# A change to a kernel

A Trainium2 kernel in Tile. Each change is traced through the code before it is run; then its result is given, and at the end why.

## The inputs

From the reference program:

~~~python
kernel_name = 'mk_prb_d2_jaxref_r8_2dc23b'
~~~

The reference program's inputs, by name, type and shape:

~~~text
L0_attn_x: float32 [4, 1024, 128]
L0_attn_Wq: float32 [128, 128]
L0_attn_bq: float32 [128]
L0_attn_Wkv: float32 [16, 128]
L0_attn_bkv: float32 [16]
L0_attn_Wo: float32 [128, 128]
L0_attn_bo: float32 [128]
L0_ffn_q_w: float32 [1024, 128]
L0_ffn_k_w: float32 [1024, 128]
L0_ffn_v_w: float32 [64, 128, 128]
L0_ffn_o_w: float32 [64, 128, 128]
L0_ffn_sel_v_w: float32 [64, 128]
L0_ffn_sel_o_w: float32 [64, 128]
L0_ffn_route_scale: float32 [1]
L1_attn_Wq: float32 [128, 128]
L1_attn_bq: float32 [128]
L1_attn_Wk: float32 [128, 128]
L1_attn_bk: float32 [128]
L1_attn_Wv: float32 [128, 128]
L1_attn_bv: float32 [128]
L1_attn_Wo: float32 [128, 128]
L1_attn_bo: float32 [128]
L1_attn_proj: float32 [16, 64, 8]
L1_ffn_gate_w: float32 [128, 8]
L1_ffn_gate_b: float32 [8]
L1_ffn_w1: float32 [8, 128, 512]
L1_ffn_b1: float32 [8, 512]
L1_ffn_w2: float32 [8, 512, 128]
L1_ffn_b2: float32 [8, 128]
L1_ffn_ws1: float32 [128, 512]
L1_ffn_bs1: float32 [512]
L1_ffn_ws2: float32 [512, 128]
L1_ffn_bs2: float32 [128]
~~~

## The kernel

This version passes the check below. Parts that the changes do not touch are left out, as marked.

~~~python
from contextlib import ExitStack
import concourse.bass as bass
import concourse.tile as tile
from concourse import bass_isa, mybir
from concourse.bass import ds, ts
from concourse.masks import make_identity, make_upper_triangular
from concourse._compat import with_exitstack
F32 = mybir.dt.float32
I32 = mybir.dt.int32
BF16 = mybir.dt.bfloat16
AF = mybir.ActivationFunctionType
ALU = mybir.AluOpType
AX = mybir.AxisListType
PSUM = bass.MemoryType.PSUM
P = 128
B, T, D = 4, 1024, 128
NT = T // P
EPS_LN = 1e-5
NH, HD = 16, 8
NG = NH // 4
NPART = 3
NPAIR = NPART * NPART * HD
NSTACK = NPAIR + NPART
SCALING = HD ** -0.5
SH, SE = 8, 8
SSCALE = P ** -0.5
FJ = 64
FNORM = HD ** -0.25
FRATIO = FJ ** -0.5
EPS_FEAT, EPS_DEN = 1e-4, 1e-2
ME, MH = 8, 512
MHC = MH // P
TC = 512
MB = 256
SLOTS = B * T
NBLK = 2 * SLOTS // MB + ME - 1
PER = SLOTS // MB
ROW = D + 2
def bcast(ap, n):
    ap = ap.unsqueeze(len(ap.shape))
    return ap.to_broadcast(list(ap.shape[:-1]) + [n])
@with_exitstack
def two_layers(ctx: ExitStack, tc: tile.TileContext, a: dict, out: bass.AP):
    nc = tc.nc
    const = ctx.enter_context(tc.tile_pool(name="const", bufs=1))
    banks = ctx.enter_context(tc.tile_pool(name="banks", bufs=8, space=PSUM))
    rt = ctx.enter_context(tc.tile_pool(name="rt", bufs=1))
    ctx.enter_context(tc.manual_schedule(engines={mybir.EngineType.PE}))
    def small(name):
        return banks.tile([P, 512], F32, tag="small", name=name)
    accum = small
    def fixed(shape, name):
        return const.tile(shape, F32, tag=name, name=name)
    x = [fixed([P, NT, D], f"x{b}") for b in range(B)]
    def load_x(b):
        nc.sync.dma_start(x[b], a["x"][b].rearrange("(n p) d -> p n d", p=P))
    load_x(0)
    ident = fixed([P, P], "ident")
    make_identity(nc, ident)
    identb = const.tile([P, P], BF16, tag="identb", name="identb")
    nc.vector.tensor_copy(identb, ident)
    eps_ln = fixed([P, 1], "eps_ln")
    nc.gpsimd.memset(eps_ln, EPS_LN)
    first = fixed([P, SE], "first")
    for e in range(SE):
        nc.gpsimd.memset(first[:, e : e + 1], float(SE - e))
    sel = fixed([P, 2 * SH * SE], "sel")
    nc.sync.dma_start(sel[:, 0 : SH * SE], a["sel_vT"])
    nc.sync.dma_start(sel[:, SH * SE :], a["sel_oT"])
    rs = fixed([P, 1], "rs")
    nc.sync.dma_start(rs, a["route_scale"].unsqueeze(0).to_broadcast([P, 1]))
    wq0 = fixed([P, D], "wq0")
    nc.sync.dma_start(wq0, a["Wq0T"])
    bq0 = fixed([P, 1], "bq0")
    for g in range(NG):
        nc.sync.dma_start(
            bq0[ts(g, 4 * HD), :], a["bq0"][:, :, g].rearrange("i d -> (i d)").unsqueeze(1)
        )
    wk0 = fixed([P, NSTACK], "wk0")
    nc.gpsimd.memset(wk0[:, NPAIR:], 0.0)
    nc.sync.dma_start(
        wk0[:, 0:NPAIR].rearrange("e (r d) -> e r d", d=HD),
        a["Wkv0T"][:, 0:HD].unsqueeze(1).to_broadcast([P, NPAIR // HD, HD]),
    )
    bk0 = fixed([NSTACK, 1], "bk0")
    nc.gpsimd.memset(bk0, 1.0)
    keep = fixed([NSTACK, 2], "keep")
    nc.gpsimd.memset(keep, 0.0)
    minus1 = fixed([P, HD], "minus1")
    nc.gpsimd.memset(minus1, -1.0)
    for i in range(NPART):
        for j in range(NPART):
            r = 24 * i + HD * j
            nc.sync.dma_start(bk0[r : r + HD, :], a["bkv0"][0:HD].unsqueeze(1))
            for k in range(j):
                nc.sync.dma_start(keep[r : r + HD, k : k + 1], minus1[0:HD, 0:1])
    wv0 = fixed([P, HD], "wv0")
    nc.sync.dma_start(wv0, a["Wkv0T"][:, HD : 2 * HD])
    bv0 = fixed([P, HD], "bv0")
    nc.sync.dma_start(bv0, a["bkv0"][HD : 2 * HD].unsqueeze(0).to_broadcast([P, HD]))
    wo0 = fixed([P, D], "wo0")
    nc.sync.dma_start(wo0, a["Wo0T"])
    bo0 = fixed([P, D], "bo0")
    nc.sync.dma_start(bo0, a["bo0"].unsqueeze(0).to_broadcast([P, D]))
    xnT = [fixed([P, T], f"xnT{b}") for b in range(B)]
    gw = fixed([P, ME], "gw")
    gb = fixed([P, ME], "gb")
    NB = ME + 2
    comb = fixed([P, B, NT, NB], "comb")
    nc.gpsimd.memset(comb[:, :, :, ME:NB], 1.0)
    share = fixed([P, 2, B, NT], "share")
    before_me = fixed([P, P], "before_me")
    make_upper_triangular(nc, before_me, 1.0, diag=False)
    all_ones = fixed([P, P], "all_ones")
    nc.gpsimd.memset(all_ones, 1.0)
    begin = fixed([P, ME], "begin")
    nc.vector.tensor_scalar(begin, first, -float(SLOTS), float(SLOTS * SE), ALU.mult, ALU.add)
    filled = fixed([P, ME], "filled")
    nc.vector.tensor_copy(filled, begin)
    hbm = ctx.enter_context(tc.tile_pool(name="hbm", bufs=1, space=bass.MemoryType.DRAM))
    sorted_x = hbm.tile([ME * SLOTS + MB, ROW], F32, tag="sorted_x", name="sorted_x")
    sums = [hbm.tile([B * T + P, D], F32, tag=f"sum{q}", name=f"sum{q}") for q in range(2)]
    token = const.tile([P, B * NT + 1], I32, tag="token", name="token")
    nc.gpsimd.iota(token, pattern=[[P, B * NT + 1]], base=0, channel_multiplier=1)
    moments = {}
    def layernorm(layer, b, pool):
        mv = rt.tile([P, NT, 2], F32, tag="mv", name=f"mv{layer}_{b}")
        for n in range(NT):
            st = pool.tile([P, 6], F32, tag="st", name=f"st{layer}_{b}_{n}", bufs=2)
            nc.vector.bn_stats(st, x[b][:, n, :])
            nc.vector.bn_aggr(mv[:, n, :], st)
            if n % 2:
                yield
        rstd = rt.tile([P, NT], F32, tag="rstd", name=f"rstd{layer}_{b}")
        nc.scalar.activation(rstd, mv[:, :, 1], AF.Sqrt, bias=eps_ln)
        nc.vector.reciprocal(rstd, rstd)
        moments[b] = mv, rstd
        for q in range(NT // 4):
            xn = pool.tile([P, 4, D], F32, tag="xn", name=f"xn{layer}_{b}_{q}")
            for c in range(4):
                n = 4 * q + c
                nc.vector.tensor_scalar(
                    xn[:, c, :], x[b][:, n, :], mv[:, n, 0:1], rstd[:, n : n + 1],
                    ALU.subtract, ALU.mult,
                )
            yield
            pt = small(f"lnT{layer}_{b}_{q}")
            for c in range(4):
                nc.tensor.transpose(pt[:, ts(c, P)], xn[:, c, :], ident)
            nc.scalar.copy(xnT[b][:, ts(q, 512)], pt)
            yield
    def top_two(pool, v, groups, low, name, found, ohs=(None, None)):
        def new(n, shape):
            return pool.tile(shape, F32, tag="top_" + n, name=f"{name}_{n}")
        full = [P, groups, SE]
        fb = first.unsqueeze(1).to_broadcast(full)
        for k in range(2):
            m = new(f"m{k}", [P, groups])
            oh = new(f"oh{k}", full) if ohs[k] is None else ohs[k]
            r = new("r", [P, groups])
            nc.vector.tensor_reduce(m, v, axis=AX.X, op=ALU.max)
            nc.vector.tensor_tensor(oh, v, bcast(m, SE), ALU.is_equal)
            nc.vector.tensor_tensor(oh, oh, fb, ALU.mult)
            nc.vector.tensor_reduce(r, oh, axis=AX.X, op=ALU.max)
            nc.vector.tensor_tensor(oh, oh, bcast(r, SE), ALU.is_equal)
            if k == 0:
                nc.vector.scalar_tensor_tensor(v, oh, low, v, ALU.mult, ALU.add)
            found += [m, oh]
            yield
    def weigh(dst, oh0, w0, oh1, w1):
        nc.gpsimd.tensor_tensor(oh0, oh0, bcast(w0, SE), ALU.mult)
        nc.gpsimd.tensor_tensor(oh1, oh1, bcast(w1, SE), ALU.mult)
        nc.gpsimd.tensor_tensor(dst, oh0, oh1, ALU.add)
    def router(b):
        pl = small(f"router{b}")
        for n in range(NT):
            nc.tensor.matmul(
                pl[:, ts(n, ME)], lhsT=xnT[b][:, ts(n, P)], rhs=gw, start=True, stop=True
            )
        lg = rt.tile([P, NT, ME], F32, tag="lg", name=f"lg{b}")
        nc.vector.tensor_tensor(
            lg, pl[:, 0 : NT * ME].rearrange("p (n e) -> p n e", e=ME),
            gb.unsqueeze(1).to_broadcast([P, NT, ME]), ALU.add,
        )
        found = []
        yield from top_two(rt, lg, NT, -1e30, f"r{b}", found)
        m0, oh0, m1, oh1 = found
        mask = rt.tile([P, NT, ME], F32, tag="mask", name=f"mask{b}")
        nc.vector.tensor_tensor(mask, oh0, oh1, ALU.add)
        yield
        pc = small(f"before{b}")
        for k, m in enumerate((before_me, all_ones)):
            nc.tensor.matmul(
                pc[:, ts(k, NT * ME)], lhsT=m, rhs=mask.rearrange("p n e -> p (n e)"),
                start=True, stop=True,
            )
        pcv = pc[:, 0 : 2 * NT * ME].rearrange("p (k n e) -> p k n e", k=2, n=NT)
        for n in range(NT):
            nc.vector.tensor_tensor(mask[:, n, :], pcv[:, 0, n, :], filled, ALU.add)
            nc.vector.tensor_tensor(filled, pcv[:, 1, n, :], filled, ALU.add)
        slot = rt.tile([P, 2, NT], F32, tag="slot", name=f"slot{b}")
        for k, oh in enumerate((oh0, oh1)):
            to = rt.tile([P, NT, ME], F32, tag="to", name=f"to{b}_{k}")
            nc.vector.tensor_tensor(to, oh, mask, ALU.mult)
            nc.vector.tensor_reduce(slot[:, k, :], to, axis=AX.X, op=ALU.add)
        at_slot = rt.tile([P, 2, NT], I32, tag="at_slot", name=f"at_slot{b}")
        nc.vector.tensor_copy(at_slot, slot)
        ex = rt.tile([P, NT], F32, tag="ex", name=f"ex{b}")
        nc.vector.tensor_tensor(ex, m1, m0, ALU.subtract)
        nc.scalar.activation(ex, ex, AF.Exp)
        nc.vector.tensor_scalar(m0, ex, 1.0, None, ALU.add)
        nc.vector.reciprocal(share[:, 0, b, :], m0)
        nc.vector.tensor_tensor(share[:, 1, b, :], ex, share[:, 0, b, :], ALU.mult)
        weigh(comb[:, b, :, 0:ME], oh0, share[:, 0, b, :], oh1, share[:, 1, b, :])
        yield
        mv, rstd = moments[b]
        for n in range(NT):
            for k in range(2):
                xn = rt.tile([P, ROW], F32, tag="xslot", name=f"xslot{b}_{n}_{k}", bufs=2)
                nc.vector.tensor_scalar(
                    xn[:, 0:D], x[b][:, n, :], mv[:, n, 0:1], rstd[:, n : n + 1],
                    ALU.subtract, ALU.mult,
                )
                i = b * NT + n
                nc.gpsimd.tensor_copy(xn[:, D : D + 1].bitcast(I32), token[:, i : i + 1])
                nc.gpsimd.tensor_copy(xn[:, D + 1 : ROW], share[:, k, b, n : n + 1])
                nc.gpsimd.indirect_dma_start(
                    out=sorted_x[:, :],
                    out_offset=bass.IndirectOffsetOnAxis(ap=at_slot[:, k, n : n + 1], axis=0),
                    in_=xn[:, :], in_offset=None,
                )
            if n % 2:
                yield
    with ExitStack() as l0:
        pre = l0.enter_context(tc.tile_pool(name="pre0", bufs=1))
        wst = l0.enter_context(tc.tile_pool(name="wst", bufs=2))
        sw = l0.enter_context(tc.tile_pool(name="sw", bufs=2))
        at = l0.enter_context(tc.tile_pool(name="at", bufs=2))
        dram = l0.enter_context(tc.tile_pool(name="dram", bufs=2, space=bass.MemoryType.DRAM))
        def switch_gates(b):
            pr = sw.tile([P, NT, 2 * SH * SE], F32, tag="ps", name=f"pr{b}")
# ... lines 242 to 257 left out
            gates[b] = pre.tile([P, NT, 2 * SH * SE], F32, tag="gates", name=f"gates{b}", bufs=2)
            to = gates[b].rearrange("p n (g e) -> p (n g) e", e=SE)
            oh1 = sw.tile([P, SE, P], F32, tag="gs", name=f"g_oh1{b}", bufs=3)
# ... lines 261 to 263 left out
            den = pre.tile([P, ng], F32, tag="den", name=f"den{b}")
# ... lines 265 to 277 left out
        def mqa_prepare(b):
            qf = at.tile([P, T], F32, tag="f0", name=f"qf0_{b}", bufs=1)
# ... lines 280 to 288 left out
            qd = dram.tile([NPART, P, T], BF16, tag="qd0", name=f"qd0_{b}")
            for i in range(NPART):
                if i > 0:
                    nc.vector.tensor_tensor(qf, qf, qp, ALU.subtract)
                qp = at.tile([P, T], BF16, tag="qp0", name=f"qp0_{b}_{i}")
# ... lines 294 to 296 left out
            kf = at.tile([P, T], F32, tag="f0", name=f"kf0_{b}", bufs=1)[0:NSTACK, :]
            ks = at.tile([NSTACK, T], BF16, tag="ks0", name=f"ks0_{b}")
# ... lines 299 to 314 left out
            va = at.tile([P, NT, 32], F32, tag="va0", name=f"va0_{b}")
# ... lines 316 to 326 left out
            ob = at.tile([64, NH, NH, HD], F32, tag="ob0", name=f"ob0_{b}", bufs=1)
# ... lines 328 to 330 left out
        def mqa_load(b, g):
            qd = state[b][0]
            qs = at.tile([NSTACK, 4, T], BF16, tag="qs0", name=f"qs0_{b}_{g}", bufs=3)
            for i in range(NPART):
                for j in range(NPART):
                    r = 24 * i + HD * j
                    nc.sync.dma_start(
                        qs[r : r + HD],
                        qd[i, ts(g, 4 * HD), :].rearrange("(h d) t -> d h t", d=HD),
                    )
            queries[b, g] = qs
        def mqa_maxima(b, g):
            ks = state[b][1]
            qs = queries[b, g]
            nm = at.tile([P, 4, NT], F32, tag="nm0", name=f"nm0_{b}_{g}")
            halves = at.tile([P, 4, NT, 2], F32, tag="nmh0", name=f"nmh0_{b}_{g}")
# ... lines 347 to 361 left out
            nmp = at.tile([P, NT, NPART, 4], BF16, tag="nmp0", name=f"nmp0_{b}_{g}")
# ... lines 363 to 369 left out
            nmT = at.tile([NPART * 4, T], BF16, tag="nmT0", name=f"nmT0_{b}_{g}", bufs=1)
# ... lines 371 to 381 left out
        def mqa_values(b, g):
            _, ks, va, ob = state[b]
            qs = queries.pop((b, g))
            yield
            for c in range(2):
                ov = accum(f"ov{b}_{g}_{c}")
                ready = []
                def weigh_values():
                    for kt, pTs in ready:
                        for i, pT in enumerate(pTs):
                            nc.tensor.matmul(
                                ov[32 * i : 32 * i + 32, :], lhsT=va[:, kt, :], rhs=pT,
                                start=(kt == 0), stop=(kt == NT - 1),
                            )
                    ready.clear()
                for kt in range(NT):
                    pTs = []
                    for i in range(4):
# ... lines 400 to 404 left out
                        pT = at.tile(
# ... lines 406 to 416 left out
                os_ = at.tile([P, 512], F32, tag="os0", name=f"os0_{b}_{g}_{c}", bufs=1)
# ... lines 418 to 423 left out
                rc = at.tile([P, 4, 4], F32, tag="rc0", name=f"rc0_{b}_{g}_{c}")
                nc.vector.reciprocal(rc, pv[:, :, :, HD])
                for s in range(2):
                    rows = slice(64 * s, 64 * s + 64)
                    to = ob[:, ts(g, 4), ts(c, 8), :].rearrange("u i (k s) d -> u s k i d", s=2)
                    nc.vector.tensor_tensor(
                        to[:, s], pv[rows, :, :, 0:HD], bcast(rc[rows], HD), ALU.mult
                    )
        def mqa_out(b):
            ob = state.pop(b)[3]
            yield
            aT = at.tile([P, 64, NH], F32, tag="f0", name=f"aT0_{b}", bufs=1)
# ... lines 436 to 448 left out
            for q in range(2):
                po = small(f"o0p{b}_{q}")
                for c in range(4):
                    nc.tensor.matmul(
                        po[:, ts(c, P)], lhsT=aTf[:, ts(4 * q + c, P)], rhs=wo0,
                        start=True, stop=True,
                    )
                xs = x[b][:, ts(q, 4), :].rearrange("p n d -> p (n d)")
                nc.vector.tensor_tensor(xs, xs, po, ALU.add)
                yield
            if b == 0:
                nc.sync.dma_start(gw, a["gate_w"])
                nc.sync.dma_start(gb, a["gate_b"].unsqueeze(0).to_broadcast([P, ME]))
                empty = sw.tile([P, SE, P], F32, tag="gs", name="empty", bufs=3)
                empty = empty.rearrange("p e d -> p (e d)")[:, 0:ROW]
                nc.gpsimd.memset(empty, 0.0)
                for to in sums:
                    n = B * NT + 1
                    nc.sync.dma_start(
                        to.rearrange("(n p) d -> p n d", p=P),
                        empty[:, 0:D].unsqueeze(1).to_broadcast([P, n, D]),
                    )
                full = sw.tile([P, SE, P], F32, tag="gs", name="nobody", bufs=3)
                nobody = full.rearrange("p e d -> p (e d)")[:, 0:ROW]
                nc.gpsimd.memset(nobody, 0.0)
                nc.gpsimd.tensor_copy(
                    nobody[:, D : D + 1].bitcast(I32), token[:, B * NT : B * NT + 1]
                )
                n = (ME * SLOTS + MB) // P
                nc.sync.dma_start(
                    sorted_x.rearrange("(n p) d -> p n d", p=P),
                    nobody.unsqueeze(1).to_broadcast([P, n, ROW]),
                )
            yield from layernorm(1, b, pre)
            yield from router(b)
        def first_attention():
            groups = [(b, g) for b in range(B) for g in range(NG)]
            for r in range(len(groups) + 1):
                sub = []
                if r > 1 and groups[r - 2][1] == NG - 1:
                    sub.append(mqa_out(groups[r - 2][0]))
                if r > 0:
                    sub.append(mqa_values(*groups[r - 1]))
                if r < len(groups):
                    b, g = groups[r]
                    if g == NG - 1 and b + 1 < B:
                        while b + 1 not in rows:
                            yield
                        sub.append(mqa_prepare(b + 1))
                    elif g < NG - 1:
                        mqa_load(b, g + 1)
                    sub.append(mqa_maxima(b, g))
                while sub:
                    for it in list(sub):
                        if next(it, sub) is sub:
                            sub.remove(it)
                    yield
            yield from mqa_out(B - 1)
        gates = {}
        qkm = pre.tile([P, SH, P], F32, tag="qkm", name="qkm")
        unit = {}
        def switch_load(u):
            b, h = divmod(u, SH)
            vw = wst.tile([P, SE, P], F32, tag="vw", name=f"vw{u}")
            ow = wst.tile([P, SE, P], F32, tag="ow", name=f"ow{u}")
            if b == 0:
                qk = wst.tile([P, 2, P], F32, tag="qk", name=f"qk{u}")
                nc.sync.dma_start(qk[:, 0, :], a["q_wT"][:, ts(h, P)])
                nc.sync.dma_start(qk[:, 1, :], a["k_wT"][:, ts(h, P)])
                unit[u, "qk"] = qk
            nc.sync.dma_start(vw, a["v_w"][ts(h, SE)].rearrange("e d p -> d e p"))
            nc.sync.dma_start(ow, a["o_w"][ts(h, SE)].rearrange("e p d -> p e d"))
            unit[u, "w"] = vw.rearrange("d e p -> d (e p)"), ow.rearrange("p e d -> p (e d)")
        def switch_scores(u):
            if (u, "qk") not in unit:
                return
            qk = unit.pop((u, "qk"))
            pt = small(f"qkT{u}")
            for j in range(2):
                nc.tensor.transpose(pt[:, ts(j, P)], qk[:, j, :], ident)
            qkT = sw.tile([P, 512], F32, tag="cTs", name=f"qkT{u}")
# ... lines 530 to 534 left out
            )
            nc.vector.tensor_scalar(qkm[:, u, :], pa[:, 0:P], SSCALE, None, ALU.mult)
        def switch_queries(u):
            b, h = divmod(u, SH)
            qT = sw.tile([P, T], F32, tag="qTs", name=f"qTs{u}")
            for c in range(2):
                ps = small(f"qks{u}_{c}")
                nc.tensor.matmul(
                    ps, lhsT=qkm[:, h, :], rhs=xnT[b][:, ts(c, 512)], start=True, stop=True
                )
                nc.scalar.copy(qT[:, ts(c, 512)], ps)
            unit[u, "q"] = qT
        def add_experts(g):
            nc.gpsimd.tensor_tensor(g[:, 0:4, :], g[:, 0:4, :], g[:, 4:8, :], ALU.add)
            nc.gpsimd.tensor_tensor(g[:, 0:2, :], g[:, 0:2, :], g[:, 2:4, :], ALU.add)
        def switch_values(u, n):
            b, h = divmod(u, SH)
            if n == 0:
                unit[u, "v"] = sw.tile([P, NT, P], F32, tag="vs", name=f"vs{u}")
            v = unit[u, "v"]
            g = sw.tile([P, SE, P], F32, tag="gs", name=f"gv{u}_{n}", bufs=3)
            for c in range(2):
# ... lines 557 to 561 left out
                nc.vector.tensor_tensor(
                    g[:, ts(c, 4), :], pv.rearrange("p (e c) -> p e c", e=4),
                    bcast(gates[b][:, n, ds(h * SE + 4 * c, 4)], P), ALU.mult,
                )
            add_experts(g)
            nc.gpsimd.tensor_tensor(v[:, n, :], g[:, 0, :], g[:, 1, :], ALU.add)
        def switch_softmax(u, n):
            b, h = divmod(u, SH)
            qT = unit[u, "q"]
            p = sw.tile([P, T], F32, tag="ps", name=f"ps{u}_{n}")
# ... lines 572 to 577 left out
            nm = sw.tile([P, 1], F32, tag="nms", name=f"nms{u}_{n}")
            nc.vector.tensor_reduce(nm, p, axis=AX.X, op=ALU.max, negate=True)
            sm = sw.tile([P, 1], F32, tag="sms", name=f"sms{u}_{n}", bufs=2 * NT)
            nc.scalar.activation(p, p, AF.Exp, bias=nm, accum_out=sm)
            unit[u, "p", n], unit[u, "sum", n] = p, sm
        def switch_transpose(u, n):
            qg, qt = divmod(n, 4)
            if qt == 0:
                unit[u, "pT", qg] = sw.tile(
                    [P, NT, 512], F32, tag="pTs", name=f"pTs{u}_{qg}", bufs=1
                )
            p, pT = unit.pop((u, "p", n)), unit[u, "pT", qg]
            for k4 in range(2):
                pt = small(f"pTp{u}_{n}_{k4}")
# ... lines 592 to 595 left out
                if k4 == 0:
                    nc.vector.tensor_copy(dst, src)
                else:
                    nc.scalar.copy(dst, src)
        def switch_context(u, qg):
            pT, v = unit.pop((u, "pT", qg)), unit[u, "v"]
            cp = accum(f"cp{u}_{qg}")
            for kt in range(NT):
                nc.tensor.matmul(
                    cp, lhsT=v[:, kt, :], rhs=pT[:, kt, :],
                    start=(kt == 0), stop=(kt == NT - 1),
                )
            cT = sw.tile([P, 512], F32, tag="cTs", name=f"cTs{u}_{qg}")
            nc.scalar.copy(cT, cp)
            unit[u, "c", qg] = cT
        def switch_output(u, n):
            b, h = divmod(u, SH)
            qg, qt = divmod(n, 4)
            cT, sm = unit[u, "c", qg], unit.pop((u, "sum", n))
            nc.vector.reciprocal(sm, sm)
            go = sw.tile([P, SE], F32, tag="go", name=f"go{u}_{n}")
            nc.vector.tensor_scalar(
                go, gates[b][:, n, ds((SH + h) * SE, SE)], sm, None, ALU.mult
            )
            g = sw.tile([P, SE, P], F32, tag="gs", name=f"g_o{u}_{n}", bufs=3)
# ... lines 621 to 633 left out
        U = SH * B
        weights = (3.2, 2.2, 2.2, 1.8, 3.2, 2.2, 2.2, 1.8)
        steps0 = (NG * B + 1) * 38
        PACE = [w * steps0 / ((U - 0.5) * sum(weights)) for w in weights]
        LATER = {5: (4,), 6: (5,), 7: (6, 7)}
        VALUES = {1: (0,), 2: (1,), 3: (2, 3), **LATER}
        def run(it):
            for _ in it:
                pass
        def row_ahead(b):
            yield from layernorm(0, b, pre)
            rows.add(b)
            yield from switch_gates(b)
        rows = set()
        switch_load(0)
        run(layernorm(0, 0, pre))
        gates_0 = switch_gates(0)
        run(switch_scores(0))
        switch_queries(0)
        prepared = mqa_prepare(0)
        next(prepared)
        for b in range(1, B):
            load_x(b)
        steps = first_attention()
        credit = 0.0
        aside = None
        for u in range(U + 1):
            b, h = divmod(u, SH)
            for n in range(NT):
                def attend(share):
                    nonlocal credit
                    credit += share * PACE[n]
                    while credit >= 1.0:
                        credit -= 1.0
                        if next(steps, steps) is steps:
                            credit = -1e9
                if u == 0 and n < 4:
                    next(gates_0, None)
                    next(gates_0, None)
                    next(prepared, None)
                    next(prepared, None)
                    if n == 3:
                        run(gates_0)
                        run(prepared)
                if u == 0 and n == 0:
                    switch_load(1)
                elif n == 5 and u + 2 < U and u > 0 or u == 0 and n == 7:
                    switch_load(u + 2 if u else 2)
                if u < U:
                    switch_softmax(u, n)
                if u > 0 or n >= 4:
                    attend(0.4)
                if n > 0 and u < U:
                    switch_transpose(u, n - 1)
                elif n == 0 and u > 0:
                    switch_transpose(u - 1, NT - 1)
                if u > 0 and 1 <= n <= 3:
                    switch_output(u - 1, n + 3)
                    if n == 3:
                        switch_output(u - 1, NT - 1)
                elif u < U and n >= 5:
                    switch_output(u, n - 5)
                    if n == 7:
                        switch_output(u, 3)
                if u > 0 or n >= 4:
                    attend(0.3)
                if h == SH - 3 and n == 0 and b + 1 < B:
                    aside = row_ahead(b + 1)
                if aside is not None and next(aside, aside) is aside:
                    aside = None
                if u == 0:
                    if n == 3:
                        for i in range(NT):
                            switch_values(0, i)
                if u + 1 < U:
                    for i in ({4: range(4), **LATER} if u == 0 else VALUES).get(n, ()):
                        switch_values(u + 1, i)
                if n == 4 and u < U:
                    switch_context(u, 0)
                elif n == 0 and u > 0:
                    switch_context(u - 1, 1)
                if n == 5 and u + 1 < U:
                    scores = switch_scores(u + 1)
                if n in (5, 6) and u + 1 < U:
                    next(scores, None)
                if n == 7 and u + 1 < U:
                    switch_queries(u + 1)
                if u > 0 or n >= 4:
                    attend(0.3)
        run(steps)
    ctx.enter_context(
        tc.manual_schedule(engines={mybir.EngineType.PE, mybir.EngineType.SP})
    )
    fw = ctx.enter_context(tc.tile_pool(name="fw", bufs=1))
    fa = ctx.enter_context(tc.tile_pool(name="fa", bufs=1))
    ff = ctx.enter_context(tc.tile_pool(name="ff", bufs=2))
    nd = ctx.enter_context(tc.tile_pool(name="nd", bufs=2, space=bass.MemoryType.DRAM))
    def late(shape, name):
        return fw.tile(shape, F32, tag=name, name=name)
    w1a, bqk1 = {}, {}
    for n, bn in (("Wk1T", "bk1"), ("Wq1T", "bq1"), ("Wv1T", None)):
        w1a[n] = late([P, D], n)
        nc.sync.dma_start(w1a[n], a[n])
        if bn:
            bqk1[bn] = late([P, 1], bn)
            nc.sync.dma_start(bqk1[bn], a[bn].unsqueeze(1))
    bd = late([P, 4, FJ], "bd")
    nc.gpsimd.memset(bd, 0.0)
    for h in range(NH):
        queue = (nc.sync, nc.scalar)[h % 2]
        queue.dma_start(bd[HD * h : HD * (h + 1), h % 4, :], a["projT"][h])
    bdf = bd.rearrange("p h j -> p (h j)")
    b1 = late([P, ME + 1, MHC], "b1")
    nc.sync.dma_start(b1[:, 0:ME, :], a["b1T"])
    nc.sync.dma_start(b1[:, ME, :], a["bs1T"])
    ws1, ws2 = late([P, MH], "ws1"), late([P, MHC, D], "ws2")
    nc.sync.dma_start(ws1, a["ws1"])
    nc.sync.dma_start(ws2, a["ws2"].rearrange("(c p) d -> p c d", p=P))
    bv1 = late([P, D], "bv1")
    nc.sync.dma_start(bv1, a["bv1"].unsqueeze(0).to_broadcast([P, D]))
    hsum = late([P, NH], "hsum")
    nc.vector.tensor_reduce(
        hsum, ident.rearrange("p (h d) -> p h d", d=HD), axis=AX.X, op=ALU.add
    )
    nc.vector.tensor_scalar(hsum, hsum, 0.5, None, ALU.mult)
    ones = late([P, 2], "ones")
    nc.gpsimd.memset(ones, 1.0)
    bias2 = late([NB, D], "bias2")
    nc.sync.dma_start(bias2[0:ME, :], a["b2"])
    nc.sync.dma_start(bias2[ME : ME + 1, :], a["bs2"].unsqueeze(0))
    nc.sync.dma_start(bias2[ME + 1 : ME + 2, :], a["bo1"].unsqueeze(0))
    own = late([P, 2], "own")
    nc.gpsimd.memset(own, 0.0)
# ... lines 767 to 777 left out
    count = fw.tile([P, NBLK + 1], I32, tag="count", name="count")
    nc.gpsimd.iota(count, pattern=[[1, NBLK + 1]], base=0, channel_multiplier=0)
    num = late([P, NBLK + 1], "num")
    nc.vector.tensor_copy(num, count)
    def brief(k, n, m, name):
        t = fw.tile([P, 512], F32, tag=f"brief{k}", name=name)
        return t[:, 0 : n * m].rearrange("p (n m) -> p n m", m=m)
    nb = late([P, ME], "nb")
    nc.vector.tensor_tensor(nb, filled, begin, ALU.subtract)
    nc.vector.tensor_scalar(nb, nb, 1.0 / MB, None, ALU.mult)
    more = brief(0, ME, PER, "more")
    nc.vector.tensor_tensor(
        more, bcast(nb, PER), num[:, 0:PER].unsqueeze(1).to_broadcast([P, ME, PER]), ALU.is_gt
    )
    nc.vector.tensor_reduce(nb, more, axis=AX.X, op=ALU.add)
    upto = late([P, ME], "upto")
    nc.vector.tensor_copy(upto, nb)
    for e in range(1, ME):
        nc.vector.tensor_tensor(
            upto[:, e : e + 1], upto[:, e : e + 1], upto[:, e - 1 : e], ALU.add
        )
    past = brief(0, NBLK, ME, "past")
    full = [P, NBLK, ME]
    nc.vector.tensor_tensor(
        past, bcast(num[:, 0:NBLK], ME), upto.unsqueeze(1).to_broadcast(full), ALU.is_ge
    )
    of = late([P, 2, NBLK], "of")
# ... lines 805 to 813 left out
    block = fw.tile([P, 2, NBLK], I32, tag="block", name="block")
# ... lines 815 to 818 left out
    full = [P, NBLK, ME]
# ... lines 820 to 827 left out
    def project(b, n, wn, bn):
        dT = fa.tile([P, T], F32, tag=n + "T1", name=f"{n}T1_{b}", bufs=2 if n == "q" else 1)
        sq = fa.tile([P, T], F32, tag="sq1", name=f"{n}sq1_{b}")
# ... lines 831 to 840 left out
    def features(dT, r, name):
        dd = [small(f"dd{name}_{s}") for s in range(4)]
        for m in range(2):
            for s in range(4):
                rows = slice(32 * s, 32 * s + 32)
                nc.tensor.matmul(
                    dd[s][:, ts(m, 256)], lhsT=dT[rows, ts(2 * r + m, P)], rhs=bdf[rows, :],
                    start=True, stop=True,
                )
        return [d.rearrange("p (m h j) -> p m h j", m=2, h=4) for d in dd]
    def exps(dd, m, name):
        E = fa.tile([P, 2, 4, 4, FJ], F32, tag="E", name=name, bufs=7)
        for s in range(4):
            nc.vector.tensor_tensor(E[:, :, s], dd[s], bcast(m[:, :, s, :], FJ), ALU.subtract)
        Ef = E.rearrange("p m s h j -> p (m s h j)")
        nc.scalar.activation(Ef, Ef, AF.Exp)
        return E
# ... lines 858 to 860 left out
    def favor_keys(b):
# ... lines 862 to 881 left out
        dg = fa.tile([P, 2, NT, 4, 4], F32, tag="dg1", name=f"dg1_{b}", bufs=2)
        def diag(k, sq):
            dps = small(f"dg{b}_{k}")
            for n in range(NT):
                nc.tensor.matmul(
                    dps[:, ts(n, NH)], lhsT=sq[:, ts(n, P)], rhs=hsum, start=True, stop=True
                )
            nc.vector.tensor_copy(dg[:, k].rearrange("p n s h -> p (n s h)"), dps[:, 0:P])
# ... lines 890 to 901 left out
        sv = fa.tile([P, 2], F32, tag="sv", name=f"sv{b}")
        nc.vector.tensor_scalar(sv, vsum[:, 0:2], EPS_FEAT, None, ALU.mult)
        yield
        mk = fa.tile([P, NT, 4, 4], F32, tag="mk", name=f"mk{b}")
# ... lines 906 to 913 left out
        mx = fa.tile([P, 4, 4], F32, tag="mx", name=f"mx{b}")
# ... lines 915 to 917 left out
        stab = fa.tile([P, 4, 4], F32, tag="stab", name=f"stab{b}")
# ... lines 919 to 943 left out
        kvT = fa.tile([P, 2, 2, FJ], F32, tag="kvT", name=f"kvT{b}")
# ... lines 945 to 951 left out
        ks = fa.tile([P, 2], F32, tag="ks1", name=f"ks1_{b}", bufs=2)
        nc.vector.tensor_reduce(ks, kvT, axis=AX.XY, op=ALU.add)
# ... lines 954 to 961 left out
        kv = fa.tile([P, 2, 4, 32], F32, tag="kv", name=f"kvs{b}", bufs=2)
        nc.vector.tensor_copy(kv.rearrange("p c s d -> p (c s d)"), pt[:, 0 : 2 * P])
        favors[b] = qT, dg, kv, ks
    def favor_queries(b):
        qT, dg, kv, ks = favors.pop(b)
        qE, qfT = [], {}
        def ask(r):
            dd = features(qT, r, f"q{b}_{r}")
            mq = fa.tile([P, 2, 4, 4], F32, tag="mq", name=f"mq{b}_{r}", bufs=2)
            for s in range(4):
                nc.vector.tensor_reduce(mq[:, :, s, :], dd[s], axis=AX.X, op=ALU.max)
            nc.vector.tensor_tensor(mq, mq, dg[:, 1, ts(r, 2)], ALU.add)
            qE.append(exps(dd, mq, f"qE{b}_{r}"))
        def turn(r):
            q, half = divmod(r, 2)
            if half == 0:
                qfT[q] = fa.tile([P, 4, 2, 512], F32, tag="qfT", name=f"qfT{b}_{q}")
            for m in range(2):
                for s2 in range(2):
                    pt = small(f"qt{b}_{r}_{m}_{s2}")
                    for k in range(4):
                        s, c = 2 * s2 + k // 2, k % 2
                        nc.tensor.transpose(
                            pt[:, ts(k, P)],
                            qE[r][:, m, s, ts(c, 2), :].rearrange("p h j -> p (h j)"), ident,
                        )
                    dst = qfT[q][:, ts(s2, 2), :, ds(256 * half + P * m, P)]
                    src = pt.rearrange("p (s c q) -> p s c q", s=2, c=2)
                    if s2 == 0:
                        nc.vector.tensor_copy(dst, src)
                    else:
                        nc.scalar.copy(dst, src)
        oT, o, oTT = {}, {}, {}
        def outputs(q):
            oT[q] = fa.tile([P, 2, 512], F32, tag="oTf", name=f"oTf{b}_{q}")
# ... lines 997 to 1007 left out
        def normalise(q):
            o[q] = fa.tile([P, 4, 2, 4, 2, HD], F32, tag="o1", name=f"o1_{b}_{q}")
            nr = fa.tile([P, 2, 16, 2], F32, tag="nr", name=f"nr{b}_{q}")
# ... lines 1011 to 1028 left out
        def turn_back(q):
            pt = small(f"oT1p{b}_{q}")
            og = o[q].rearrange("p n c s r d -> p n (c s r d)")
            for n in range(4):
                nc.tensor.transpose(pt[:, ts(n, P)], og[:, n, :], ident)
            oTT[q] = fa.tile([P, 4, P], F32, tag="oT1", name=f"oT1_{b}_{q}")
            nc.scalar.copy(oTT[q].rearrange("p n d -> p (n d)"), pt)
        def add(q):
            pw = small(f"o1w{b}_{q}")
            for n in range(4):
                nc.tensor.matmul(
                    pw[:, ts(n, P)], lhsT=oTT[q][:, n, :], rhs=wo1, start=True, stop=True
                )
            xs = x[b][:, ts(q, 4), :].rearrange("p n d -> p (n d)")
            nc.vector.tensor_tensor(xs, xs, pw, ALU.add)
# ... lines 1044 to 1078 left out
    def shared():
        hTs, accs = {}, {}
        def second(t):
            pc = small(f"cT{t}")
            b, q = divmod(t, T // TC)
            for c in range(4):
                nc.tensor.matmul(
# ... lines 1086 to 1088 left out
            cT = ff.tile([NB, TC], F32, tag="cT", name=f"cTs{t}", bufs=1)
            nc.vector.tensor_copy(cT, pc[0:NB, :])
            py = small(f"py{t}")
            hT = hTs.pop(t)
            for c in range(MHC):
                nc.tensor.matmul(
                    py, lhsT=ws2[:, c, :], rhs=hT[:, c, :], start=(c == 0), stop=False
                )
            nc.tensor.matmul(py, lhsT=bias2, rhs=cT, start=False, stop=True)
            accs[t] = ff.tile([P, TC], F32, tag="acc", name=f"acc{t}", bufs=1)
            nc.scalar.copy(accs[t], py)
        def third(t):
            b, q = divmod(t, T // TC)
            acc = accs.pop(t)
            pt = small(f"yT{t}")
            for n in range(4):
                nc.tensor.transpose(pt[:, ts(n, P)], acc[:, ts(n, P)], ident)
            xs = x[b][:, ts(q, 4), :].rearrange("p n d -> p (n d)")
            nc.vector.tensor_tensor(xs, xs, pt, ALU.add)
        for t in range(B * T // TC + 1):
            if t < B * T // TC:
                b, q = divmod(t, T // TC)
                hT = hTs[t] = ff.tile([P, MHC, TC], F32, tag="hT", name=f"hT{t}", bufs=1)
                for c in range(MHC):
                    ph = small(f"ph{t}_{c}")
                    nc.tensor.matmul(
                        ph, lhsT=ws1[:, ts(c, P)], rhs=xnT[b][:, ts(q, TC)],
                        start=True, stop=True,
                    )
                    nc.scalar.activation(hT[:, c, :], ph, AF.Gelu, bias=b1[:, ME, c : c + 1])
            if t > 0:
                third(t - 1)
            yield
            if t < B * T // TC:
                second(t)
                yield
    def experts():
        rows_of = sorted_x.rearrange("(k q p) d -> k p q d", q=MB // P, p=P)
        loaded, turned, hidden = {}, {}, {}
        def load(j):
            at = nc.sync.value_load(block[0:1, 1, j : j + 1], min_val=0, max_val=ME * PER)
            e = nc.sync.value_load(block[0:1, 0, j : j + 1], min_val=0, max_val=ME - 1)
            xg = ff.tile([P, MB // P, ROW], F32, tag="xg", name=f"xg{j}", bufs=4)
            nc.sync.dma_start(xg, rows_of[ds(at, 1)].rearrange("o p q d -> p (o q) d"))
            w1 = ff.tile([P, MH], F32, tag="w1", name=f"w1_{j}", bufs=3)
            nc.sync.dma_start(w1, a["w1"][ds(e, 1)].rearrange("o d m -> d (o m)"))
            w2 = ff.tile([P, MHC, D], F32, tag="w2", name=f"w2_{j}", bufs=3)
            nc.sync.dma_start(w2, a["w2"][ds(e, 1)].rearrange("o (c p) d -> p (o c) d", p=P))
            loaded[j] = xg, w1, w2
        def turn(j):
            pt = small(f"xgT{j}")
            for q in range(MB // P):
                nc.tensor.transpose(pt[:, ts(q, P)], loaded[j][0][:, q, 0:D], ident)
            turned[j] = ff.tile([P, MB], F32, tag="xgT", name=f"xgT{j}")
            nc.vector.tensor_copy(turned[j], pt[:, 0:MB])
        def one(j):
            w1, xT = loaded[j][1], turned.pop(j)
            hT = hidden[j] = ff.tile([P, MHC, MB], F32, tag="hb", name=f"hb{j}")
            for c2 in range(MHC // 2):
                ph = small(f"pb{j}_{c2}")
                for k in range(2):
                    nc.tensor.matmul(
                        ph[:, ts(k, MB)], lhsT=w1[:, ts(2 * c2 + k, P)], rhs=xT,
                        start=True, stop=True,
                    )
                for k in range(2):
                    c = 2 * c2 + k
                    nc.scalar.activation(
                        hT[:, c, :], ph[:, ts(k, MB)], AF.Gelu, bias=b1s[:, j, c : c + 1]
                    )
        def two(j):
            xg, _, w2 = loaded.pop(j)
            hT = hidden.pop(j)
            py = small(f"pe{j}")
            for q in range(MB // P):
                for c in range(MHC):
                    nc.tensor.matmul(
                        py[:, ts(q, D)], lhsT=hT[:, c, ts(q, P)], rhs=w2[:, c, :],
                        start=(c == 0), stop=(c == MHC - 1),
                    )
            yb = ff.tile([P, MB // P, D], F32, tag="yb", name=f"yb{j}")
            for q in range(MB // P):
                nc.vector.tensor_scalar(
                    yb[:, q, :], py[:, ts(q, D)], xg[:, q, D + 1 : ROW], None, ALU.mult
                )
                nc.gpsimd.indirect_dma_start(
                    out=sums[q][:, :],
                    out_offset=bass.IndirectOffsetOnAxis(
                        ap=xg[:, q, D : D + 1].bitcast(I32), axis=0
                    ),
                    in_=yb[:, q, :], in_offset=None, compute_op=ALU.add,
                )
        for j in range(NBLK + 3):
            if j < NBLK:
                load(j)
            if 0 <= j - 1 < NBLK:
                turn(j - 1)
            if 0 <= j - 2 < NBLK:
                one(j - 2)
                yield
            if 0 <= j - 3 < NBLK:
                two(j - 3)
                yield
    def run(*its):
        its = list(its)
        while its:
            for it in list(its):
                if next(it, its) is its:
                    its.remove(it)
                yield
    def fill():
        yield from shared()
        yield from experts()
    filler = fill()
    due = 0.0
    for k, (rows_now, rate) in enumerate((
        ((0,), 0.84), ((0, 1), 0.45), ((1, 2), 0.45), ((2, 3), 0.45), ((3,), 1.2),
    )):
        its = [favor_queries(rows_now[0])] if k else [favor_keys(0)]
        its += [favor_keys(b) for b in rows_now[1:]]
        for _ in run(*its):
            due += rate
            while due >= 1.0:
                due -= 1.0
                next(filler, None)
    for _ in filler:
        pass
    for b in range(B):
        for q in range(T // TC):
            xs = x[b][:, ts(q, 4), :]
            for to in sums:
                y = ff.tile([P, MH], F32, tag="w1", name=f"y{b}_{q}", bufs=3)
                y = y.rearrange("p (n d) -> p n d", d=D)
                rows = to[ds(b * T + q * TC, TC), :]
                nc.sync.dma_start(y, rows.rearrange("(n p) d -> p n d", p=P))
                nc.vector.tensor_tensor(xs, xs, y, ALU.add)
            nc.sync.dma_start(out[b, ts(q, TC), :].rearrange("(n p) d -> p n d", p=P), xs)
def _layout(i):
    L0, F0, L1, F1 = "L0_attn_", "L0_ffn_", "L1_attn_", "L1_ffn_"
    return {
        "x": i[L0 + "x"],
        "Wq0T": i[L0 + "Wq"].T,
        "bq0": i[L0 + "bq"].reshape(NG, 4, HD).transpose(1, 2, 0),
        "Wkv0T": i[L0 + "Wkv"].T,
        "bkv0": i[L0 + "bkv"],
        "Wo0T": i[L0 + "Wo"].T,
        "bo0": i[L0 + "bo"],
        "q_wT": i[F0 + "q_w"].T,
        "k_wT": i[F0 + "k_w"].T,
        "v_w": i[F0 + "v_w"],
        "o_w": i[F0 + "o_w"],
        "sel_vT": i[F0 + "sel_v_w"].T,
        "sel_oT": i[F0 + "sel_o_w"].T,
        "route_scale": i[F0 + "route_scale"],
        "Wq1T": i[L1 + "Wq"].T,
        "bq1": i[L1 + "bq"],
        "Wk1T": i[L1 + "Wk"].T,
        "bk1": i[L1 + "bk"],
        "Wv1T": i[L1 + "Wv"].T,
        "bv1": i[L1 + "bv"],
        "Wo1T": i[L1 + "Wo"].T,
        "bo1": i[L1 + "bo"],
        "projT": i[L1 + "proj"].transpose(0, 2, 1),
        "gate_w": i[F1 + "gate_w"],
        "gate_b": i[F1 + "gate_b"],
        "w1": i[F1 + "w1"],
        "b1T": i[F1 + "b1"].reshape(ME, MHC, P).transpose(2, 0, 1),
        "w2": i[F1 + "w2"],
        "b2": i[F1 + "b2"],
        "ws1": i[F1 + "ws1"],
        "bs1T": i[F1 + "bs1"].reshape(MHC, P).T,
        "ws2": i[F1 + "ws2"],
        "bs2": i[F1 + "bs2"],
    }
def kernel(**inputs):
# ... lines 1264 to 1268 left out
    for name, v in _layout({k: _np.asarray(v) for k, v in inputs.items()}).items():
        v = _np.ascontiguousarray(v)
        arrays[f"in_{name}_dram"] = v
        args[name] = nc.dram_tensor(
            f"in_{name}_dram", v.shape, mybir.dt.from_np(v.dtype), kind="ExternalInput"
        ).ap()
    out = nc.dram_tensor("out_0_dram", (B, T, D), F32, kind="ExternalOutput").ap()
    with tile.TileContext(nc) as tc:
# ... lines 1277 to 1280 left out
~~~

## The check

Each version is built for the chip and then run in the instruction-level simulator with its race detector on. The run must end, and the outputs must be finite and agree with the reference within bounds. A version can fail by a data race, a semaphore race, a deadlock, NaN or inf, wrong values, a read of memory that it has not written, or a refusal by the build. The simulator fills memory that was never written with NaN and refuses most reads of bytes that still belong to an earlier tile. Tile gives a tile its slot at its first write; tiles of one tag take their slots in the order in which the code first writes them, while other ready work may be reordered; a deadlock over slots is found when the kernel is built. The race detector takes semaphore waits and drains, with what follows from them, as order. Queue order serves between TensorE's matmuls and transposes, except in the row-tile case below; on another engine it does not order a compute instruction's write after an earlier compute instruction's read, whatever the distance. It also counts as data races, when nothing orders them, two engines on one PSUM bank and 32-partition quadrant, reads included; two matmuls from different row tiles of one tiling mode into one bank and quadrant; and two Pool instructions in which different Q7 cores both read or both write the same 16 partitions, the cores being counted from each operand's start partition. A wait on an engine's compute instruction covers its earlier compute instructions. Most reads of SBUF or PSUM bytes last written under another tensor's name are refused, padding included.

## Change 1, to the kernel above

~~~diff
--- before.py
+++ after.py
@@ -118,10 +118,31 @@
     filled = fixed([P, ME], "filled")
     nc.vector.tensor_copy(filled, begin)
     hbm = ctx.enter_context(tc.tile_pool(name="hbm", bufs=1, space=bass.MemoryType.DRAM))
-    sorted_x = hbm.tile([ME * SLOTS + MB, ROW], F32, tag="sorted_x", name="sorted_x")
+    NSLOT = ME * SLOTS + 2 * P
+    sorted_x = hbm.tile([NSLOT, ROW], F32, tag="sorted_x", name="sorted_x")
     sums = [hbm.tile([B * T + P, D], F32, tag=f"sum{q}", name=f"sum{q}") for q in range(2)]
     token = const.tile([P, B * NT + 1], I32, tag="token", name="token")
     nc.gpsimd.iota(token, pattern=[[P, B * NT + 1]], base=0, channel_multiplier=1)
+    nobody = fixed([P, 2, ROW], "nobody")
+    nc.gpsimd.memset(nobody, 0.0)
+    number = const.tile([P, 2], I32, tag="number", name="number")
+    nc.gpsimd.iota(number, pattern=[[1, 2]], base=B * T, channel_multiplier=2)
+    nc.vector.tensor_scalar(
+        nobody[:, :, D].bitcast(I32), number, B * T + P - 1, None, ALU.bitwise_and
+    )
+    def clear():
+        for to, full, n in (
+            (sorted_x.rearrange("(n p k) d -> p n (k d)", p=P, k=2),
+             nobody.rearrange("p k d -> p (k d)"), NSLOT // (2 * P)),
+            (sums[0].rearrange("(n p) d -> p n d", p=P), nobody[:, 0, 0:D], B * NT + 1),
+            (sums[1].rearrange("(n p) d -> p n d", p=P), nobody[:, 0, 0:D], B * NT + 1),
+        ):
+            for k in range(0, n, 8):
+                m = min(8, n - k)
+                nc.sync.dma_start(
+                    to[:, k : k + m], full.unsqueeze(1).to_broadcast([P, m, full.shape[-1]])
+                )
+                yield
     moments = {}
     def layernorm(layer, b, pool):
         mv = rt.tile([P, NT, 2], F32, tag="mv", name=f"mv{layer}_{b}")
@@ -459,26 +480,6 @@
             if b == 0:
                 nc.sync.dma_start(gw, a["gate_w"])
                 nc.sync.dma_start(gb, a["gate_b"].unsqueeze(0).to_broadcast([P, ME]))
-                empty = sw.tile([P, SE, P], F32, tag="gs", name="empty", bufs=3)
-                empty = empty.rearrange("p e d -> p (e d)")[:, 0:ROW]
-                nc.gpsimd.memset(empty, 0.0)
-                for to in sums:
-                    n = B * NT + 1
-                    nc.sync.dma_start(
-                        to.rearrange("(n p) d -> p n d", p=P),
-                        empty[:, 0:D].unsqueeze(1).to_broadcast([P, n, D]),
-                    )
-                full = sw.tile([P, SE, P], F32, tag="gs", name="nobody", bufs=3)
-                nobody = full.rearrange("p e d -> p (e d)")[:, 0:ROW]
-                nc.gpsimd.memset(nobody, 0.0)
-                nc.gpsimd.tensor_copy(
-                    nobody[:, D : D + 1].bitcast(I32), token[:, B * NT : B * NT + 1]
-                )
-                n = (ME * SLOTS + MB) // P
-                nc.sync.dma_start(
-                    sorted_x.rearrange("(n p) d -> p n d", p=P),
-                    nobody.unsqueeze(1).to_broadcast([P, n, ROW]),
-                )
             yield from layernorm(1, b, pre)
             yield from router(b)
         def first_attention():
@@ -655,6 +656,7 @@
         for b in range(1, B):
             load_x(b)
         steps = first_attention()
+        cleared = clear()
         credit = 0.0
         aside = None
         for u in range(U + 1):
@@ -718,6 +720,8 @@
                     next(scores, None)
                 if n == 7 and u + 1 < U:
                     switch_queries(u + 1)
+                if n in (1, 3, 6) and 0 < u < SH:
+                    next(cleared, None)
                 if u > 0 or n >= 4:
                     attend(0.3)
         run(steps)
@@ -1124,25 +1128,30 @@
                 yield
     def experts():
         rows_of = sorted_x.rearrange("(k q p) d -> k p q d", q=MB // P, p=P)
-        loaded, turned, hidden = {}, {}, {}
+        loaded, seconds, turned, hidden, whose = {}, {}, {}, {}, {}
         def load(j):
             at = nc.sync.value_load(block[0:1, 1, j : j + 1], min_val=0, max_val=ME * PER)
+            xg = ff.tile([P, MB // P, ROW], F32, tag="xg", name=f"xg{j}", bufs=3)
+            nc.sync.dma_start(xg, rows_of[ds(at, 1)].rearrange("o p q d -> p (o q) d"))
             e = nc.sync.value_load(block[0:1, 0, j : j + 1], min_val=0, max_val=ME - 1)
-            xg = ff.tile([P, MB // P, ROW], F32, tag="xg", name=f"xg{j}", bufs=4)
-            nc.sync.dma_start(xg, rows_of[ds(at, 1)].rearrange("o p q d -> p (o q) d"))
             w1 = ff.tile([P, MH], F32, tag="w1", name=f"w1_{j}", bufs=3)
             nc.sync.dma_start(w1, a["w1"][ds(e, 1)].rearrange("o d m -> d (o m)"))
+            loaded[j] = xg, w1
+        def load_second(j):
+            e = nc.sync.value_load(block[0:1, 0, j : j + 1], min_val=0, max_val=ME - 1)
             w2 = ff.tile([P, MHC, D], F32, tag="w2", name=f"w2_{j}", bufs=3)
             nc.sync.dma_start(w2, a["w2"][ds(e, 1)].rearrange("o (c p) d -> p (o c) d", p=P))
-            loaded[j] = xg, w1, w2
+            seconds[j] = w2
         def turn(j):
             pt = small(f"xgT{j}")
             for q in range(MB // P):
                 nc.tensor.transpose(pt[:, ts(q, P)], loaded[j][0][:, q, 0:D], ident)
             turned[j] = ff.tile([P, MB], F32, tag="xgT", name=f"xgT{j}")
             nc.vector.tensor_copy(turned[j], pt[:, 0:MB])
+            whose[j] = ff.tile([P, MB // P, 2], F32, tag="whose", name=f"whose{j}", bufs=6)
+            nc.gpsimd.tensor_copy(whose[j], loaded[j][0][:, :, D:ROW])
         def one(j):
-            w1, xT = loaded[j][1], turned.pop(j)
+            w1, xT = loaded.pop(j)[1], turned.pop(j)
             hT = hidden[j] = ff.tile([P, MHC, MB], F32, tag="hb", name=f"hb{j}")
             for c2 in range(MHC // 2):
                 ph = small(f"pb{j}_{c2}")
@@ -1157,8 +1166,7 @@
                         hT[:, c, :], ph[:, ts(k, MB)], AF.Gelu, bias=b1s[:, j, c : c + 1]
                     )
         def two(j):
-            xg, _, w2 = loaded.pop(j)
-            hT = hidden.pop(j)
+            w2, hT, to = seconds.pop(j), hidden.pop(j), whose.pop(j)
             py = small(f"pe{j}")
             for q in range(MB // P):
                 for c in range(MHC):
@@ -1166,15 +1174,15 @@
                         py[:, ts(q, D)], lhsT=hT[:, c, ts(q, P)], rhs=w2[:, c, :],
                         start=(c == 0), stop=(c == MHC - 1),
                     )
-            yb = ff.tile([P, MB // P, D], F32, tag="yb", name=f"yb{j}")
+            yb = ff.tile([P, MB // P, D], F32, tag="yb", name=f"yb{j}", bufs=3)
             for q in range(MB // P):
                 nc.vector.tensor_scalar(
-                    yb[:, q, :], py[:, ts(q, D)], xg[:, q, D + 1 : ROW], None, ALU.mult
+                    yb[:, q, :], py[:, ts(q, D)], to[:, q, 1:2], None, ALU.mult
                 )
                 nc.gpsimd.indirect_dma_start(
                     out=sums[q][:, :],
                     out_offset=bass.IndirectOffsetOnAxis(
-                        ap=xg[:, q, D : D + 1].bitcast(I32), axis=0
+                        ap=to[:, q, 0:1].bitcast(I32), axis=0
                     ),
                     in_=yb[:, q, :], in_offset=None, compute_op=ALU.add,
                 )
@@ -1183,6 +1191,8 @@
                 load(j)
             if 0 <= j - 1 < NBLK:
                 turn(j - 1)
+            if 0 <= j - 1 < NBLK:
+                load_second(j - 1)
             if 0 <= j - 2 < NBLK:
                 one(j - 2)
                 yield
@@ -1213,16 +1223,24 @@
                 next(filler, None)
     for _ in filler:
         pass
-    for b in range(B):
-        for q in range(T // TC):
-            xs = x[b][:, ts(q, 4), :]
-            for to in sums:
-                y = ff.tile([P, MH], F32, tag="w1", name=f"y{b}_{q}", bufs=3)
-                y = y.rearrange("p (n d) -> p n d", d=D)
-                rows = to[ds(b * T + q * TC, TC), :]
-                nc.sync.dma_start(y, rows.rearrange("(n p) d -> p n d", p=P))
-                nc.vector.tensor_tensor(xs, xs, y, ALU.add)
-            nc.sync.dma_start(out[b, ts(q, TC), :].rearrange("(n p) d -> p n d", p=P), xs)
+    parts = [(b, q) for b in range(B) for q in range(T // TC)]
+    terms = {}
+    for k, (b, q) in enumerate(parts):
+        if k % 2 == 0:
+            y = fa.tile([P, 2, 4, 4, FJ], F32, tag="E", name=f"y{k}", bufs=7)
+            y = y.rearrange("p a b c d -> p (a b c d)").rearrange(
+                "p (k n d) -> p k n d", k=4, d=D
+            )
+        for m, to in enumerate(sums):
+            rows = to[ds(b * T + q * TC, TC), :]
+            terms[k, m] = y[:, 2 * (k % 2) + m]
+            nc.sync.dma_start(terms[k, m], rows.rearrange("(n p) d -> p n d", p=P))
+    for k, (b, q) in enumerate(parts):
+        xs = x[b][:, ts(q, 4), :]
+        for m in range(2):
+            nc.vector.tensor_tensor(xs, xs, terms[k, m], ALU.add)
+        queue = nc.scalar if k % 2 else nc.sync
+        queue.dma_start(out[b, ts(q, TC), :].rearrange("(n p) d -> p n d", p=P), xs)
 def _layout(i):
     L0, F0, L1, F1 = "L0_attn_", "L0_ffn_", "L1_attn_", "L1_ffn_"
     return {
~~~

### Trace

1. The diff, in order.
 - Setup: `NSLOT = ME * SLOTS + 2 * P` for `sorted_x`. New const tiles are `nobody` [128, 2, 130] and `number` [128, 2] I32, made with memset, iota and a VectorE `bitwise_and`. A new generator `clear()` fills `sorted_x`, `sums[0]` and `sums[1]` in pieces.
 - `mqa_out`, `b == 0`: the two `gs` tiles and the three whole-tensor fills go.
 - Main loop: `cleared = clear()`, and `next(cleared, None)` under a condition on `u` and `n`.
 - `experts`: `xg` goes from 4 to 3 slots. `w2` moves to `load_second`. `whose` (6 slots) holds the token and share. `yb` gets 3 slots.
 - Tail: `y` moves from tag `w1` to tag `E`, the loads come first, and output DMAs alternate between SP and ACT.

2. Shapes of the new fill. NSLOT = 8·4096 + 256 = 33024, the same as `ME * SLOTS + MB`. `"(n p k) d -> p n (k d)"` with p=128, k=2 gives n = 129 and rows of 260 floats, matching `"p k d -> p (k d)"` of `nobody`. A piece is [128, m, 260] on both sides, the source repeating by step 0. The Trainium skill's DMA page lets a source repeat and forbids that only for a destination; each destination row is named once. The shapes agree.

3. Are the dummy tokens right? `number[p,k]` = 4096 + 2p + k, from 4096 to 4351. The mask is 4096+127 = 4223, so bit 12 and the low seven bits stay: 4096 + ((2p+k) mod 128). Row r = 256n + 2p + k is read by `rows_of` as q = (r mod 256)//128, partition r mod 128. The token on partition p' is therefore 4096 + p' for both q. That is one distinct dummy row per partition, at most 4223, inside the 4224 rows of `sums`. The share column is 0 from the memset. Whether the builder encodes the integer immediate as raw bits is not printed; the vector page says the raw-bit mode takes a raw pattern. Nothing printed contradicts the value 4223.

4. How many pieces does `clear()` hold? The loop is `for k in range(0, n, 8)`, one `dma_start` and one `yield` per trip.
 - `sorted_x`: n = 33024//256 = 129, so k = 0, 8, ..., 128: 17 pieces, the last with m = 1.
 - `sums[0]`: n = B·NT + 1 = 33, so k = 0, 8, 16, 24, 32: 5 pieces, the last with m = 1.
 - `sums[1]`: 5 pieces.
 The total is 27, and each `next` issues exactly one.

5. How many calls are made? The only call is `if n in (1, 3, 6) and 0 < u < SH: next(cleared, None)`, with SH = 8. `u` takes 1 to 7 and each has three matching `n`.
 - u=1: calls 1, 2, 3 (`sorted_x` k = 0, 8, 16).
 - u=4: calls 10, 11, 12 (`sorted_x` k = 72, 80, 88).
 - u=6: calls 16, 17, 18 (`sorted_x` k = 120 and 128, then `sums[0]` k = 0).
 - u=7: calls 19, 20, 21 (`sums[0]` k = 8, 16, 24).
 There are 21 calls for 27 pieces. At u=8 the condition is false.

6. Is the remainder drained elsewhere? After the loop comes `run(steps)`, which runs the attention generator only. The diff has no `run(cleared)`, and `cleared` has no other mention. Left-out lines such as 621 to 633 lie in functions defined earlier, and no hunk changes them to use the new name. The missing pieces are `sums[0]` k = 32 (rows 4096 to 4223) and all five of `sums[1]`.

7. Does anything else fill `sums[1]`? The removed block did: `for to in sums:` with one DMA over n = 33. The only other write is the scatter in `two`, for q = 1: `out=sums[q][:, :]` with `compute_op=ALU.add`. The DMA page describes an accumulate as reading its destination and writing it later. With no prior fill, the destination holds the simulator's NaN, so NaN + y = NaN. A token that no q = 1 row names keeps the fill untouched.

8. Does that reach the output? The tail runs `for m, to in enumerate(sums)`, reads `rows` of `sums[1]` for each (b, q), and adds `terms[k, m]` into `xs`, which goes to `out`. Every token row 0..4095 of `sums[1]` is read, so every output row depends on a row of `sums[1]`. The unfilled dummy rows of `sums[0]` stay out of the tail, which reads rows 0..4095 only. This follows from loop counts, not from a schedule.

9. Is `sorted_x` filled before `router(0)` scatters into it? The last of its 17 pieces is call 17, at u=6, n=3. `mqa_out(0)` is appended at r = 5. With about 31.5 units of pace over 17 rounds of about 1.85 units each, round 5 starts near u = 9.8. The fill is issued first in the code, and Tile's dependence on the DRAM tile orders the two. This place closes.

10. Slots in `experts`. At trip j, `load(j)` needs the `xg` slot of j−3, whose readers are `turn(j-3)`: the transposes and the `whose` copy, issued at trip j−2. `w1` of j−3 is last read by `one(j-3)` at trip j−1. `load_second(j-1)` at trip j needs the `w2` slot of j−4, last read by `two(j-4)` at trip j−1. All releases come before the waiting SP DMA in code order, so there is no cycle. `whose[j]` is written at j+1 and read at j+3, leaving three alive against six slots.

11. `nc.gpsimd.tensor_copy(whose[j], ...)` moves token bits as F32, a subnormal such as 4096's pattern. The Trainium skill does not say whether GpSimd keeps subnormals in such a copy. The operands are both SBUF, and `xg` is fully written by its DMA, so access is legal. Any fault here would touch scatter rows and come on top of step 8.

12. Tail. `y` of tag `E` has 2·4·4·64 = 2048 floats, rearranged to 4·4·128 = 2048. Four tiles are taken from seven slots, and terms (k, m) use indices 2(k%2)+m, 0 to 3. Each quarter is written by its DMA before its add. Output DMAs on SP and ACT are both hardware-generated and read `xs` after the adds. Nothing fails here on its own.

13. Space. `nobody` and `number` add about 1.1 KiB; `experts` drops one `xg` slot of about 1 KiB, adds one `yb` slot of 1 KiB and 192 bytes of `whose`. The totals depend on left-out tiles (the `pT` slots among them) and cannot be formed.

14. Weighing. One fault is certain on every schedule: 21 of 27 clearing steps are issued, so `sums[1]` is never cleared and the accumulating scatter adds onto NaN fill. The stated simulator fills unwritten memory with NaN, so the failure is expected to show as NaN in the sums. A report worded as a read of unwritten memory is the nearest alternative. The immediate and the subnormal copy rank far below.

Verdict before the run: it produces NaN or inf (chance of passing: 3 in 100).

### Result

The version produced NaN or inf.

~~~text
NonfiniteError: sum1_160 has 65536 nan elements, 100%
~~~

## Trying a fix

Steps 4 to 8 found this fault: 21 calls for 27 pieces. The message's `sum1` is `sums[1]`, none of whose five pieces is issued; 65536 is 512 rows of 128, one tail load. A repair can issue the six missing pieces; in this loop the calling condition sets their number.

~~~diff
--- before.py
+++ after.py
@@ -721,5 +721,5 @@
                 if n == 7 and u + 1 < U:
                     switch_queries(u + 1)
-                if n in (1, 3, 6) and 0 < u < SH:
+                if n in (1, 3, 5, 6) and 0 < u < SH:
                     next(cleared, None)
                 if u > 0 or n >= 4:
~~~

Four calls in each of seven rounds make 28, so all 27 pieces are issued and the last call only ends the generator. The 17 pieces of `sorted_x` now end at u = 5, still before `router(0)`. No tile or byte is added. What remains is a fault the NaN may have hidden: the integer immediate of the dummy tokens, the token bits copied as F32, or a race reported only at the end. Chance of passing: 88 in 100.

The patched version passed the check.

The run confirms that six more pieces were all that the check missed; the patched version was not run on a chip. The patch cures the fault and adds no order beyond the missing fills. It gives up no part of the change, only the wider spacing of the pieces. A drain of `cleared` beside `run(steps)` would serve too, so long as the loop still issues every piece of `sorted_x` before `router(0)` scatters; a piece issued after that would overwrite scattered rows. That `router(0)` comes later rests on step 9's estimate, which uses left-out lines.

## Why change 1 failed

The rule is arithmetic from the code: a generator issues only as many pieces as it is stepped, and here nothing drains the rest. It decides the case because `compute_op=ALU.add` adds to what its destination holds, and the tail loads those rows. In the kernel above, the single whole-tensor fill in `for to in sums:` protected the scatter and the final loads. A chip would be harmed too: the Trainium skill's DMA page says that an accumulate reads its destination, so leftover DRAM contents would enter the sums (not run).

The trace in hindsight. Steps 4 and 5 decided it and hold: 27 pieces against 21 calls. Steps 6 to 8 ruled out another drain and followed the gap to the tail's loads. The result settles that the report is NaN, not a refused read of unwritten memory, as step 14 expected. The patched version's pass settles for the simulator the doubt of step 11 (token bits copied as F32), and shows that the space which step 13 could not total suffices. Of step 3 it shows that the `bitwise_and` immediate builds and does no visible harm. Step 9's round estimate and step 13 touched left-out lines; neither carried the verdict.

To carry over. When a one-shot fill is split into a generator stepped from a loop, count its yields against the calls the loop condition allows, and see that every piece, by those calls or by a drain, is issued before the first access that relies on it, be it a read, an accumulate or a write that the fill must not erase.
